# A change to a kernel

A Trainium2 kernel in raw Bass. Each change is traced through the code before it is run; then its result is given, and at the end why.

## The inputs

From the reference program:

~~~python
kernel_name = 'mk_metaformer_d4_conv_nchw256_r4_406051'
~~~

The reference program's inputs, by name, type and shape:

~~~text
x: float32 [8, 64, 16, 16]
L0_conv_Wq: float32 [64, 64]
L0_conv_bq: float32 [64]
L0_conv_Wk: float32 [64, 64]
L0_conv_bk: float32 [64]
L0_conv_Wv: float32 [128, 64]
L0_conv_bv: float32 [128]
L0_conv_Wf: float32 [64, 64]
L0_conv_bf: float32 [64]
L0_conv_bn_gamma: float32 [64]
L0_conv_bn_beta: float32 [64]
L0_conv_bn_mean: float32 [64]
L0_conv_bn_var: float32 [64]
L0_ffn_router_w: float32 [8, 64]
L0_ffn_w1: float32 [8, 64, 64]
L0_ffn_b1: float32 [8, 64]
L0_ffn_w2: float32 [8, 64, 64]
L0_ffn_b2: float32 [8, 64]
L1_conv_qkv_w: float32 [192, 64]
L1_conv_qkv_b: float32 [192]
L1_conv_fc_w: float32 [4, 4]
L1_conv_fc_b: float32 [4]
L1_conv_ln_g: float32 [16]
L1_conv_ln_b: float32 [16]
L1_conv_proj_w: float32 [64, 64]
L1_conv_proj_b: float32 [64]
L1_ffn_gate_w: float32 [64, 16]
L1_ffn_gate_b: float32 [16]
L1_ffn_w1: float32 [16, 64, 128]
L1_ffn_w2: float32 [16, 64, 128]
L1_ffn_w3: float32 [16, 128, 64]
L2_conv_phi_w: float32 [24, 256]
L2_conv_phi_b: float32 [24]
L2_conv_rms_w: float32 [256]
L2_conv_alpha_pre: float32 [1]
L2_conv_alpha_post: float32 [1]
L2_conv_alpha_res: float32 [1]
L2_conv_conv_w: float32 [64, 64, 3, 3]
L2_conv_conv_b: float32 [64]
L2_ffn_router_w: float32 [8, 64]
L2_ffn_w1: float32 [8, 64, 64]
L2_ffn_b1: float32 [8, 64]
L2_ffn_w2: float32 [8, 64, 64]
L2_ffn_b2: float32 [8, 64]
L3_conv_codebook: float32 [256, 64]
L3_ffn_gate_w: float32 [64, 8]
L3_ffn_gate_b: float32 [8]
L3_ffn_W1: float32 [8, 64, 128]
L3_ffn_b1: float32 [8, 128]
L3_ffn_W2: float32 [8, 128, 64]
L3_ffn_b2: float32 [8, 64]
~~~

## The kernel

This version passes the check below. Parts that the changes do not touch are left out, as marked.

~~~python
import concourse.bass as bass
from concourse import mybir
from contextlib import ExitStack
B, C, H, W = 8, 64, 16, 16
P = 128
NT = B * H * W // P
HALF = NT // 2
NPIX = H * W
DILS = (1, 2, 4, 8)
PADX = 8
CODES = 256
EPS_C, EPS_T = 1e-6, 1e-5
MOE = [dict(E=8, D2=64, act="gelu", skip=True, norm=True, swiglu=False),
       dict(E=16, D2=128, act="silu", skip=False, norm=True, swiglu=True),
       dict(E=8, D2=64, act="gelu", skip=True, norm=True, swiglu=False),
       dict(E=8, D2=128, act="gelu", skip=False, norm=False, swiglu=False)]
# ... lines 17 to 36 left out
WSCALE = 64.0
CSCALE = 16.0
SPREAD = [0, 2]
# ... lines 40 to 43 left out
SPLIT_COLS = 512
# ... lines 45 to 52 left out
    at, where = 0, {}
# ... lines 54 to 57 left out
def metaformer(nc: bass.Bass, dram, codebook, out):
    fp32, fp16, i32, u32 = mybir.dt.float32, mybir.dt.float16, mybir.dt.int32, mybir.dt.uint32
# ... lines 60 to 63 left out
    with ctx:
# ... lines 65 to 68 left out
        packs, K = {}, {}
# ... lines 70 to 81 left out
        packs["half"] = sb("pack_half", [P, width], fp16)[:, :]
        for name, (at, rows, cols) in where.items():
            K[name] = packs["half"][0:rows, at:at + cols]
        at, _, cols = where["sel0"]
        K["sel0_rows"] = packs["half"][0:P, at:at + cols]
        WH, WL = {}, {}
        for _, name in SPLIT + [("", "mix"), ("", "projs")]:
# ... lines 89 to 91 left out
        res = sb("res", [P, NT, C])
        base = sb("base", [P, NT, C])
        xn = sb("xn", [P, NT, C])
        xt = sb("xt", [P, NT, 2, C], fp16)
        xs = sb("xs", [P, NT * P], fp16)
        bst = sb("bst", [P, NT, 6])
        mean = sb("mean", [P, NT])
        gap = sb("gap", [P, NT])
        veps = sb("veps", [P, 64])
        rstd = sb("rstd", [P, 64])
        seed = sb("seed", [P, 64], i32)
# ... lines 103 to 128 left out
        stk = q1
# ... lines 130 to 132 left out
        fx = sb("fx", [P, NT, C])
# ... lines 134 to 165 left out
        HIGH_LAG, LAG, PLAIN_LAG = 2, 5, 3
# ... lines 167 to 174 left out
        bank = [ctx.enter_context(nc.psum_tensor(f"bank{i}", [P, 512], fp32)) for i in range(8)]
        loaded = {pk: sem("loaded_" + pk) for pk in packs}
        S = {n: sem(n) for n in (
            "vec_step src_ready high_ready low_ready halves_T chan_act chan_vec weight_scaled weight_high weight_low_pool weight_low_vec "
            "consts_set qkv_out qkv_in sq_ready qk_normed q_T q_chan kv_out kv_sq "
            "norm_begun kvn_out heads_ready gate_out gmax_ready gexp_ready gated wf_in wf_out "
            "logits_out sub_ready exp_ready comb_ready comb_T comb_act comb_vec b2_ready "
            "h_out act_out cb_out weighted out_added routed b2_both acc_copied acc_T skip_added unit_high unit_low_vec unit_low_pool second_out acc_in "
# ... lines 183 to 187 left out
        chunks = 4
        SPL = ["ln0", "ln1", "ln2", "stk", "fln", "ln3", "ln4", "ln5", "ln6", "ln7"]
        TRN = [x for x in SPL if x != "ln4"]
# ... lines 191 to 194 left out
        def added_before(m):
            return chunks * sum(units[a] for a in DIRECT if a < m)
# ... lines 197 to 201 left out
        AFTER_MOE = ("ln2", "ln4", "ln6")
# ... lines 203 to 214 left out
        def _(sp):
# ... lines 216 to 223 left out
        def _(pool):
# ... lines 225 to 231 left out
            def weight_lows(names):
                for name in names:
# ... lines 234 to 236 left out
                    for at in range(0, cols, SPLIT_COLS):
                        part = slice(at, min(at + SPLIT_COLS, cols))
# ... lines 239 to 280 left out
            nc.gpsimd.tensor_tensor(base[:, :, :], base[:, :, :], fx[:, :, :], ALU.add).then_inc(S["conv_added"], 1)
# ... lines 282 to 289 left out
        def _(act):
            for pk in ("c0", "half", "c1", "m0", "l1", "m2", "w2"):
                act.dma_start(packs[pk], dram[pk]).then_inc(loaded[pk], 16)
            def high(name, c, src=xn):
                act.wait_ge(S["src_ready"], chunks * SPL.index(name) + c + 1)
                nc.scalar.activation(xt[:, 4 * c:4 * c + 4, 0, :], src[:, 4 * c:4 * c + 4, :], ACT.Copy)\
                    .then_inc(S["high_ready"], 1)
            def split(name, between=None):
                src = {"stk": stk, "fln": fx}.get(name, xn)
                for c in range(2 if name in AFTER_MOE else 0, chunks):
                    high(name, c, src)
                if between:
                    between()
                if name in TRN:
# ... lines 304 to 309 stand in the diff
                if done >= 2:
                    act.wait_ge(S["acc_T"], done - 1)
                nc.scalar.activation(acc_out[:, c % 2, :], bank[6 + c % 2][:, 0:256], ACT.Copy)\
                    .then_inc(S["acc_copied"], 1)
# ... lines 314 to 316 left out
            def moe(m):
                cfg = MOE[m]
                E = cfg["E"]
                for h in range(2):
                    act.wait_ge(S["sub_ready"], 2 * m + h + 1)
                    t = slice(HALF * h, HALF * h + HALF)
                    nc.scalar.activation(rp[:, t, 0:E], rl[:, t, 0:E], ACT.Exp).then_inc(S["exp_ready"], 1)
                load_table(ACT.Silu if cfg["swiglu"] else ACT.Gelu)
                if m in SPREAD:
                    act.wait_ge(S["comb_T"], 2 * SPREAD.index(m) + 1)
                    nc.scalar.activation(cT[0:2 * E, 0:1024], bank[4][0:2 * E, :].bitcast(fp16), ACT.Copy)\
                        .then_inc(S["comb_act"], 1)
                N = chunks * units[m]
                if m == 3:
                    for k in range(N):
# ... lines 332 to 335 left out
                        for dst, done in ((g, "act_out"), (gh, "unit_high")):
                            nc.scalar.activation(dst[:, n % DEPTH, :], bank[k % 4][:, :], ACT.Gelu,
                                                 bias=K["b1_3"][:, k % units[m]:k % units[m] + 1],
                                                 scale=1 / WSCALE).then_inc(S[done], 1)
# ... lines 340 to 459 left out
        def _(dve):
            V = nc.vector
            steps = [0]
            def seq(ins):
                steps[0] += 1
                ins.then_inc(S["vec_step"], 1)
                dve.wait_ge(S["vec_step"], steps[0])
            def bc(ap, n):
                return ap.unsqueeze(len(ap.shape)).broadcast_to(list(ap.shape) + [n])
            def row(ap, n):
                return ap.unsqueeze(1).broadcast_to([ap.shape[0], n] + list(ap.shape[1:]))
            def rsqrt(dst, src, n):
                bits = seed[:, 0:n]
                seq(V.tensor_scalar(bits, src.bitcast(i32), 1, None, ALU.arith_shift_right))
                seq(V.tensor_scalar(dst.bitcast(i32), bits, -1.0, float(0x5F1FFFF9), ALU.mult, ALU.add))
                tmp, part = bits.bitcast(fp32), step_part[:, 0:n]
                seq(V.scalar_tensor_tensor(tmp, dst, -0.703952253, dst, ALU.mult, ALU.mult))
                seq(V.tensor_tensor(tmp, tmp, src, ALU.mult))
                seq(V.scalar_tensor_tensor(dst, tmp, 1.68191391, dst, ALU.add, ALU.mult))
                V.scalar_tensor_tensor(tmp, dst, -1.0, dst, ALU.mult, ALU.mult)
                seq(V.tensor_scalar_mul(part, dst, 3.0 / 8))
                seq(V.tensor_tensor(tmp, tmp, src, ALU.mult))
                seq(V.scalar_tensor_tensor(tmp, tmp, 10.0 / 3, tmp, ALU.add, ALU.mult))
                seq(V.scalar_tensor_tensor(dst, tmp, 5.0, part, ALU.add, ALU.mult))
            def low(name, c, src=xn):
                t = slice(4 * c, 4 * c + 4)
# ... lines 486 to 576 stand in the diff
                dve.wait_ge(S["vec_step"], steps[0] - 1)
            def routing(m):
                cfg = MOE[m]
                E = cfg["E"]
                rank = row(K["rank8" if E == 8 else "rank16"], HALF)
# ... lines 582 to 595 stand in the diff
                    dve.wait_ge(S["vec_step"], steps[0] - 1 + h)
                    V.tensor_tensor(L, L, bc(d[0], E), ALU.subtract).then_inc(S["sub_ready"], 1)
                for h, (L, _, Kk, _, _) in enumerate(A):
                    dve.wait_ge(S["sub_ready"], 2 * m + h + 1)
                    alternate(V.scalar_tensor_tensor(Kk, L, 0.0, rank, ALU.is_equal, ALU.mult))
                for (_, _, Kk, _, _), d in zip(A, D):
# ... lines 602 to 658 left out
            def moe(m):
                cfg = MOE[m]
                routing(m)
                U = units[m]
                N = chunks * U
# ... lines 664 to 670 left out
            def turned_units(m):
                U, N = units[m], chunks * units[m]
                def residual(c):
                    done = SPREAD.index(m) * chunks + c
# ... lines 675 to 680 left out
                def add_skip(c):
                    t = slice(4 * c, 4 * c + 4)
                    V.tensor_tensor(res[:, t, :], res[:, t, :], xn[:, t, :], ALU.add).then_inc(S["skip_added"], 1)
                for k in range(N):
# ... lines 685 to 708 left out
                    if k == 8:
                        dve.wait_ge(S["acc_in"], SPREAD.index(m) * chunks + 1)
                        for step in range(4):
                            early_norm(step)
                    if k == 12:
                        dve.wait_ge(S["acc_in"], SPREAD.index(m) * chunks + 2)
                        for step in range(4, 8):
                            early_norm(step)
                    if k > 12:
                        for step in range(3 * k - 31, 3 * k - 28):
                            early_norm(step)
# ... lines 720 to 730 stand in the diff
                dve.wait_ge(S["second_out"], first_unit[m] + j + 1)
                if j >= 1:
                    dve.wait_ge(S["out_added"], added_before(m) + j)
                for t in range(4):
                    x = 4 * c + t
                    last = V.scalar_tensor_tensor(res[:, x, :], bank[4 + j % 4][:, 64 * t:64 * t + 64],
                                                  rp[:, x, e:e + 1], res[:, x, :], ALU.mult, ALU.add)
                last.then_inc(S["out_added"], 1)
            def gated_units(m):
                U, N, n0 = units[m], chunks * units[m], first_unit[m]
                for k in range(N + LAG + 1):
                    if k < N:
                        dve.wait_ge(S["act_out"], n0 + k + 1)
# ... lines 744 to 751 stand in the diff
                        early_norm(k - LAG - U)
                    if LAG + 2 * U <= k < LAG + 2 * U + 20:
                        if k == LAG + 2 * U:
                            dve.wait_ge(S["out_added"], added_before(m) + 2 * U)
                        early_norm(k - LAG - 2 * U + 4)
                    if k == LAG + 2 * U + 24:
                        dve.wait_ge(S["src_ready"], chunks * SPL.index(f"ln{2 * m + 2}") + 2)
                        low(f"ln{2 * m + 2}", 0)
# ... lines 760 to 765 stand in the diff
                    if k < N and not low_on_pool(m, k):
                        n = n0 + k
                        dve.wait_ge(S["unit_high"], added_before(m) + k + 1)
                        V.tensor_tensor(gl[:, n % DEPTH, :], g[:, n % DEPTH, :], gh[:, n % DEPTH, :],
                                        ALU.subtract).then_inc(S["unit_low_vec"], 1)
# ... lines 771 to 781 left out
                seq(V.tensor_scalar_mul(projs[:, :], K["projw"], K["lng"]))
# ... lines 783 to 792 left out
            def phi_sums():
                dve.wait_ge(loaded["l2"], 16)
                seq(V.tensor_tensor(phig[:, :, :], K["phi"].rearrange("p (k n) -> p k n", n=4), row(K["rms"], 24),
# ... lines 796 to 802 stand in the diff
                    V.scalar_tensor_tensor(WL[name], K[name], WSCALE, WH[name], ALU.mult, ALU.subtract)\
                        .then_inc(S["weight_low_vec"], 1)
            dve.wait_ge(loaded["c0"], 16)
            for n in range(8):
                dve.wait_ge(S["qkv_out"], n + 1)
                V.scalar_tensor_tensor(qkv[:, 2 * n:2 * n + 2, :],
                                       bank[n % 4][:, :].rearrange("p (t c) -> p t c", c=256), 1 / WSCALE,
                                       row(K["bqkv"], 2), ALU.mult, ALU.add).then_inc(S["qkv_in"], 1)
# ... lines 811 to 866 left out
            xR = K["xR"].rearrange("p (t c) -> p t c", c=C)
            for j in range(2):
                t = slice(8 * j, 8 * j + 8)
                dve.wait_ge(S["wf_out"], j + 1)
# ... lines 871 to 884 stand in the diff
                src = bank[n % 4][:, 0:384].rearrange("p (t c) -> p t c", c=192)
                V.scalar_tensor_tensor(q1[:, t, :], src[:, :, 0:64], 1 / WSCALE, row(K["qkvb"][:, 0:64], 2),
                                       ALU.mult, ALU.add)
                V.scalar_tensor_tensor(kvx[:, 1, PADX + 2 * n:PADX + 2 * n + 2, :, :].rearrange("p t a c -> p t (a c)"),
                                       src[:, :, 64:192], 1 / WSCALE, row(K["qkvb"][:, 64:192], 2), ALU.mult, ALU.add)\
                    .then_inc(S["kv1_in"], 1)
            dve.wait_ge(S["kv1_in"], 8)
            dve.wait_ge(S["pb_out"], 1)
            V.tensor_tensor(pbias[:, :], bank[4][:, 0:64], K["projb"], ALU.add).then_inc(S["pbias_in"], 1)
            dve.wait_ge(S["pads_set"], 8)
            for n, (r, i) in enumerate(LOGIT_ORDER):
                if r != 1:
                    dve.wait_ge(S["shift_in"], 2 * (SHIFTS.index((i, r)) + 1))
# ... lines 898 to 928 left out
            for i in range(4):
# ... lines 930 to 945 left out
                if i == 0:
                    part = tops_mem[:, :].rearrange("p (i s g) -> p i s g", i=4, s=3)
# ... lines 948 to 961 left out
            for c in range(chunks):
                x = slice(4 * c, 4 * c + 4)
                V.tensor_tensor(s3[:, 3, x, :, :], s3[:, 3, x, :, :], bc(total[:, 3, x, :], 8), ALU.mult)\
                    .then_inc(S["src_ready"], 1)
            dve.wait_ge(S["src_ready"], chunks * SPL.index("stk") + chunks)
# ... lines 967 to 989 left out
            for c in range(chunks):
                q = slice(16 * c, 16 * c + 16)
                V.tensor_tensor(f3[:, q, :], f3[:, q, :], bc(rstd[:, q], 16), ALU.mult).then_inc(S["src_ready"], 1)
            dve.wait_ge(S["src_ready"], chunks * SPL.index("fln") + chunks)
            split("fln")
            dve.wait_ge(S["proj_out"], 1)
            for h in range(2):
                t = slice(8 * h, 8 * h + 8)
# ... lines 998 to 1006 stand in the diff
            seq(V.tensor_scalar_mul(pooled[:, :], bank[6][:, P:P + 64], 1.0 / NPIX))
            seq(V.tensor_tensor(cbs[:, :], pooled[:, :], pooled[:, :], ALU.mult))
            seq(V.tensor_reduce(sc[:, 0:1], cbs[:, :], AX, ALU.add))
            seq(V.tensor_scalar(sc[:, 0:1], sc[:, 0:1], 1.0 / 64, 1e-20, ALU.mult, ALU.add))
            rsqrt(sc[:, 1:2], sc[:, 0:1], 1)
            dve.wait_ge(S["norm_out"], 1)
            seq(V.tensor_scalar_mul(code_norm[:, 0, :], bank[1][0:1, 0:CODES], WSCALE ** -2))
            V.scalar_tensor_tensor(code_norm[:, 1, :], bank[1][0:1, 0:CODES], WSCALE ** -2, code_norm[:, 0, :],
                                   ALU.mult, ALU.subtract).then_inc(S["norm_set"], 1)
# ... lines 1016 to 1021 left out
            for step in range(40):
# ... lines 1023 to 1036 left out
                seq(total)
                seq(V.reciprocal(rs4[:, :], rs4[:, :]))
                seq(V.tensor_tensor(v, v, bc(rs4[:, :], 4), ALU.mult))
            seq(V.tensor_reduce(sc[:, 4:5], hx[:, 8:24:5], AX, ALU.add))
# ... lines 1041 to 1049 stand in the diff
                for x in (2 * n, 2 * n + 1):
                    dve.wait_ge(S["nd_ready"], x + 1)
                    V.max(mx8[:, x, :], nd[:, x, :]).then_inc(S["max_ready"], 1)
                for x in (2 * n, 2 * n + 1):
                    dve.wait_ge(S["max_ready"], x + 1)
                    V.max_index(ix8[:, x, :], mx8[:, x, :], nd[:, x, :]).then_inc(S["idx_ready"], 1)
            for c in range(chunks):
                t = slice(4 * c, 4 * c + 4)
                dve.wait_ge(S[f"gathered{c}"], 16 * 4)
# ... lines 1059 to 1069 stand in the diff
            T = nc.tensor
            ident = K["ident"]
            def transposed(name):
                for j in range(2):
                    if name in AFTER_MOE:
                        pe.wait_ge(S["acc_in"], chunks * SPREAD.index(AFTER_MOE.index(name)) + 3 + j)
                    for x in range(8):
                        if x % 4 == 0:
                            pe.wait_ge(S["low_ready"], chunks * SPL.index(name) + 2 * j + x // 4 + 1)
# ... lines 1079 to 1087 stand in the diff
            def keep_warm(n, unused=7):
                for _ in range(n):
                    T.matmul(bank[unused][:, :], xs[:, 0:P], xs[:, 0:512], start=True, stop=True)
            def warm_for_norm(s, n):
                pe.wait_ge(S["norm_begun"], s + 1)
                keep_warm(n, unused=2)
            def split_weights(name):
                if name in POOL_LOWS:
                    pe.wait_ge(S["weight_low_pool"], POOL_LOWS.index(name) + 1)
                else:
                    pe.wait_ge(S["weight_low_vec"], VEC_LOWS.index(name) + 1)
            def moe(m):
                cfg = MOE[m]
                E, U = cfg["E"], units[m]
                sel = K["sel3" if m == 3 else "sel0"]
                N = chunks * U
# ... lines 1104 to 1106 left out
                def first(k):
                    n, c, un = n0 + k, k // U, k % U
                    hb = 2 if cfg["swiglu"] else 4
                    if k >= hb:
                        if m == 3:
                            pe.wait_ge(S["unit_high"], added_before(3) + k - hb + 1)
# ... lines 1113 to 1118 left out
                    for name, dst in names:
                        T.matmul(dst[:, :], WH[name][:, P * un:P * un + P], x, start=True, stop=False)
                        mm = T.matmul(dst[:, :], WL[name][:, P * un:P * un + P], x, start=False, stop=True)
                    mm.then_inc(S["h_out"], 1)
# ... lines 1123 to 1128 left out
                def second(k):
# ... lines 1130 to 1138 left out
                    for part, a in ((gh, 0), (gl, 1)):
# ... lines 1140 to 1142 left out
                        for t in range(4):
                            for b, w in ((0, WH), (1, WL)):
                                mm = T.matmul(out_bank[:, 64 * t:64 * t + 64],
# ... lines 1146 to 1150 left out
                    mm.then_inc(S["second_out"], 1)
                def tile_pairs(ap):
                    return ap.rearrange("p (u h k) -> p h u k", h=2, k=P)
                def turned_second(k):
                    n, c, un = n0 + k, k // U, k % U
                    acc = bank[6 + c % 2]
                    if un == 0:
                        if SPREAD.index(m) * chunks + c >= 2:
                            pe.wait_ge(S["acc_in"], SPREAD.index(m) * chunks + c - 1)
# ... lines 1160 to 1165 left out
                    for h in range(2):
                        mm = T.matmul(acc[64 * h:64 * h + 64, 0:256], K[f"w2_{m}"][:, 64 * un:64 * un + 64],
                                      tile_pairs(gw[:, n % DEPTH, :])[:, h], start=False, stop=(un == U - 1),
                                      skip_group_check=True)
                    mm.then_inc(S["second_out"], 1)
                def turn_back(c):
                    done = SPREAD.index(m) * chunks + c
                    pe.wait_ge(S["acc_copied"], done + 1)
                    for u in range(2):
# ... lines 1175 to 1189 stand in the diff
                if m in SPREAD:
                    for j in range(2):
                        pe.wait_ge(S["comb_ready"], 2 * SPREAD.index(m) + j + 1)
                        for x in range(8):
                            mm = T.transpose(bank[4 + j][0:2 * E, :].bitcast(fp16)[:, P * x:P * x + P],
                                             c2[:, 8 * j + x, 0:2 * E], K["identh"])
                        mm.then_inc(S["comb_T"], 1)
                    keep_warm(6)
                    pe.wait_ge(S["comb_act"], SPREAD.index(m) + 1)
                    pe.wait_ge(S["comb_vec"], SPREAD.index(m) + 1)
                    pe.wait_ge(S["b2_ready"], SPREAD.index(m) + 1)
# ... lines 1201 to 1224 left out
                for k in range(N + LAG):
                    if early_units <= k + ahead < N:
                        first(k + ahead)
                    if k >= LAG:
                        second(k - LAG)
            pe.wait_ge(loaded["half"], 16)
# ... lines 1231 to 1239 stand in the diff
                    mm = project(bank[n % 4][:, 256 * e:256 * e + 256], 2 * n + e, "wqkv")
                mm.then_inc(S["qkv_out"], 1)
            keep_warm(22, unused=5)
            for j in range(4):
                if j % 2 == 0:
                    pe.wait_ge(S["qk_normed"], j // 2 + 1)
                for e in range(2):
                    for h in range(2):
                        tt = 2 * (2 * j + e) + h
                        mm = T.matmul(bank[4][64 * h:64 * h + 64, P * j:P * j + P], qkv[:, tt, 64:128],
                                      qkv[:, tt, 128:256], start=(j == 0 and e == 0), stop=(j == 3 and e == 1),
                                      skip_group_check=True)
            mm.then_inc(S["kv_out"], 1)
            for i in range(HALF):
# ... lines 1254 to 1259 left out
                mm = T.transpose(bank[6 + i // 4][:, P * (i % 4):P * (i % 4) + P],
                                 q1[:, 2 * i:2 * i + 2, :], ident)
                if i % 4 == 3:
                    mm.then_inc(S["q_T"], 1)
            pe.wait_ge(S["q_chan"], 2)
            keep_warm(14, unused=7)
            for n, (bd, b0) in enumerate(((bdg, 2), (bdc, 0))):
                pe.wait_ge(S["heads_ready"], n + 1)
                for j in range(4):
                    mm = T.matmul(bank[b0 + j // 2][:, 256 * (j % 2):256 * (j % 2) + 256], bd[:, j, :, :].rearrange("p a c -> p (a c)"),
                                  qC[:, 2 * j:2 * j + 2, :], start=True, stop=True)
                mm.then_inc(S["gate_out"], 1)
# ... lines 1272 to 1274 left out
            for j in range(2):
                for x in range(8):
                    for h in range(2):
                        q = slice(64 * h, 64 * h + 64)
                        mm = T.matmul(bank[j][q, 64 * x:64 * x + 64],
                                      qkg[q, :, :].rearrange("p j (y x) -> p (j y) x", x=W)[:, :, 8 * j + x],
                                      wfs[q, :], start=True, stop=True, skip_group_check=True)
                mm.then_inc(S["wf_out"], 1)
            warm_for_norm(1, 20)
            transposed("ln1")
            moe(0)
            warm_for_norm(2, 14)
            transposed("ln2")
# ... lines 1288 to 1296 stand in the diff
                    mm = project(bank[n % 4][:, 192 * e:192 * e + 192], 2 * n + e, "qkvw")
                mm.then_inc(S["kv1_out"], 1)
            keep_warm(8, unused=5)
            pe.wait_ge(S["kv1_in"], 8)
            pe.wait_ge(S["pbias_in"], 1)
            for n, (i, r) in enumerate(SHIFTS):
                if n >= 4:
                    pe.wait_ge(S["shift_in"], 2 * (n - 3))
                at = P * (2 * i + r // 2)
                T.matmul(bank[4 + n % 4][:, :], K["shift"][:, at:at + P],
# ... lines 1307 to 1311 left out
            for c in range(8):
                mm = T.matmul(bank[0][:, 0:384], ident, products[:, :, :, c], start=(c == 0), stop=(c == 7))
            mm.then_inc(S["logit_summed"], 1)
            for m in range(9):
                pe.wait_ge(S["value_product"], m + 1)
                for s in range(3):
                    mm = T.matmul(bank[2 + m // 3][:, 0:256], ident, slots[m % 6][:, 256 * s:256 * s + 256],
                                  start=(m % 3 == 0 and s == 0), stop=(m % 3 == 2 and s == 2))
                mm.then_inc(S["tap_row_summed"], 1)
            for name, weight, done in (("stk", "mix", "mix_out"), ("fln", "projs", "proj_out")):
                if name == "stk":
                    keep_warm(8, unused=5)
                else:
# ... lines 1325 to 1332 stand in the diff
            transposed("ln3")
            moe(1)
            warm_for_norm(4, 14)
            pe.wait_ge(S["low_ready"], chunks * SPL.index("ln4") + chunks)
# ... lines 1337 to 1359 left out
            for x in range(NT):
                pe.wait_ge(S["stack_act"], x + 1)
                for x0, x1 in ((max(x - 1, 0), min(x + 2, 8)), (max(x - 1, 8), min(x + 2, NT))):
                    if x0 >= x1:
                        continue
                    dst = bank[x0 // 8][:, 64 * (x0 % 8):64 * (x0 % 8) + 64 * (x1 - x0)]
                    for r in range(3):
                        for w in (WH, WL):
                            taps = w["convw"][:, 192 * r + 64 * (x0 - x + 1):192 * r + 64 * (x1 - x + 1)]
                            mm = T.matmul(dst, stack[:, r, x, :], taps, start=False, stop=(x == NT - 1),
                                          skip_group_check=True)
                if x in (8, NT - 1):
                    mm.then_inc(S["conv_out"], 1)
            warm_for_norm(5, 18)
            transposed("ln5")
# ... lines 1375 to 1384 stand in the diff
                    dst = bank[n % 4][:, 256 * (x % 2):256 * (x % 2) + 256]
                    for a in range(2):
                        T.matmul(dst, minus[:, :], code_norm[:, a, :], start=(a == 0), stop=False)
                    for w in (WH, WL):
                        mm = T.matmul(dst, xs[:, P * x:P * x + P], w["cbT"], start=False, stop=(w is WL))
                mm.then_inc(S["dot_out"], 1)
# ... lines 1391 to 1393 left out
def kernel(**inputs):
# ... lines 1395 to 1410 left out
    for name, src in (("bf", "bf"), ("bng", "bn_gamma"), ("bnb", "bn_beta"), ("bnm", "bn_mean"), ("bnv", "bn_var")):
# ... lines 1412 to 1438 left out
    parts["lnb"] = np.broadcast_to(np.tile(v["L1_conv_ln_b"], 8)[:, None], (P, P))
# ... lines 1440 to 1454 left out
    for name, E, per, size in (("sel0", 8, 2, 1.0), ("sel3", 8, 1, 1.0)):
# ... lines 1456 to 1460 left out
        for name, (at, rows, cols) in where.items():
# ... lines 1462 to 1477 left out
~~~

## The check

Each version is built for the chip and then run in the instruction-level simulator with its race detector on. The run must end, and the outputs must be finite and agree with the reference within bounds. A version can fail by a data race, a semaphore race, a deadlock, NaN or inf, wrong values, a read of memory that it has not written, or a refusal by the build. The simulator fills memory that was never written with NaN and refuses most reads of bytes that still belong to an earlier tile.

## Change 1, to the kernel above

~~~diff
--- before.py
+++ after.py
@@ -304,6 +304,9 @@
                     act.wait_ge(S["halves_T"], 2 * TRN.index(name) + 1)
                     nc.scalar.activation(xs[:, 0:1024], bank[6][:, :].bitcast(fp16), ACT.Copy)\
                         .then_inc(S["chan_act"], 1)
+                    act.wait_ge(S["halves_T"], 2 * TRN.index(name) + 2)
+                    nc.scalar.activation(xs[:, 1536:2048], bank[7][:, 256:512].bitcast(fp16), ACT.Copy)\
+                        .then_inc(S["chan_act"], 1)
             def copy_out(m, c):
                 done = SPREAD.index(m) * chunks + c
                 act.wait_ge(S["second_out"], first_unit[m] + units[m] * (c + 1))
@@ -486,91 +489,123 @@
                 dve.wait_ge(S["high_ready"], chunks * SPL.index(name) + c + 1)
                 V.tensor_tensor(xt[:, t, 1, :], src[:, t, :], xt[:, t, 0, :], ALU.subtract)\
                     .then_inc(S["low_ready"], 1)
+            def channels_in(name):
+                dve.wait_ge(S["halves_T"], 2 * TRN.index(name) + 2)
+                V.tensor_copy(xs[:, 1024:1536], bank[7][:, 0:256].bitcast(fp16)).then_inc(S["chan_vec"], 1)
             def split(name):
-                src = {"stk": stk, "fln": fx}.get(name, xn)
-                for c in range(2 if name in AFTER_MOE else 0, chunks):
-                    low(name, c, src)
-                if name in TRN:
-                    dve.wait_ge(S["halves_T"], 2 * TRN.index(name) + 2)
-                    V.tensor_copy(xs[:, 1024:2048], bank[7][:, :].bitcast(fp16)).then_inc(S["chan_vec"], 1)
-            def stats(src, x0, x1, eps, signal=False):
+                for c in range(chunks):
+                    low(name, c, {"stk": stk, "fln": fx}[name])
+                channels_in(name)
+            def done(ins):
+                steps[0] += 1
+                ins.then_inc(S["vec_step"], 1)
+            def stats(src, x0, x1, signal=False):
                 for x in range(x0, x1):
                     last = V.bn_stats(bst[:, x, :], src[:, x, :])
                     if x == x0 and signal:
                         last.then_inc(S["norm_begun"], 1)
-                seq(last)
-                st, t = bst[:, x0:x1, :], slice(x0, x1)
-                V.tensor_tensor(mean[:, t], st[:, :, 1], st[:, :, 4], ALU.add)
-                V.tensor_tensor(gap[:, t], st[:, :, 1], st[:, :, 4], ALU.subtract)
-                seq(V.tensor_tensor(veps[:, t], st[:, :, 2], st[:, :, 5], ALU.add))
-                V.tensor_scalar_mul(mean[:, t], mean[:, t], 0.5)
-                V.scalar_tensor_tensor(gap[:, t], gap[:, t], 0.25, gap[:, t], ALU.mult, ALU.mult)
-                seq(V.tensor_scalar(veps[:, t], veps[:, t], 1.0 / C, eps, ALU.mult, ALU.add))
-                seq(V.tensor_tensor(veps[:, t], veps[:, t], gap[:, t], ALU.add))
-            def normed(src, x0, x1):
-                seq(V.tensor_tensor(xn[:, x0:x1, :], src[:, x0:x1, :], bc(mean[:, x0:x1], C), ALU.subtract))
-                for x in range(x0, x1, 4):
-                    V.tensor_tensor(xn[:, x:x + 4, :], xn[:, x:x + 4, :], bc(rstd[:, x:x + 4], C), ALU.mult)\
-                        .then_inc(S["src_ready"], 1)
-            def early_norm(step):
-                dve.wait_ge(S["vec_step"], steps[0])
-                t = slice(0, HALF)
+                done(last)
+            def norm_factor(x0, x1, k, eps):
+                t = slice(x0, x1)
                 a, b = bst[:, t, :], veps[:, t]
                 y, tmp, part = rstd[:, t], seed[:, t].bitcast(fp32), step_part[:, t]
-                if step < 8:
-                    last = V.bn_stats(bst[:, step, :], res[:, step, :])
-                elif step == 8:
+                if k == 0:
                     V.tensor_tensor(mean[:, t], a[:, :, 1], a[:, :, 4], ALU.add)
                     V.tensor_tensor(gap[:, t], a[:, :, 1], a[:, :, 4], ALU.subtract)
-                    last = V.tensor_tensor(b, a[:, :, 2], a[:, :, 5], ALU.add)
-                elif step == 9:
+                    done(V.tensor_tensor(b, a[:, :, 2], a[:, :, 5], ALU.add))
+                elif k == 1:
                     V.tensor_scalar_mul(mean[:, t], mean[:, t], 0.5)
                     V.scalar_tensor_tensor(gap[:, t], gap[:, t], 0.25, gap[:, t], ALU.mult, ALU.mult)
-                    last = V.tensor_scalar(b, b, 1.0 / C, EPS_C, ALU.mult, ALU.add)
-                elif step == 10:
-                    last = V.tensor_tensor(b, b, gap[:, t], ALU.add)
-                elif step == 11:
-                    last = V.tensor_scalar(seed[:, t], b.bitcast(i32), 1, None, ALU.arith_shift_right)
-                elif step == 12:
-                    last = V.tensor_scalar(y.bitcast(i32), seed[:, t], -1.0, float(0x5F1FFFF9), ALU.mult, ALU.add)
-                elif step == 13:
-                    last = V.scalar_tensor_tensor(tmp, y, -0.703952253, y, ALU.mult, ALU.mult)
-                elif step == 14:
-                    last = V.tensor_tensor(tmp, tmp, b, ALU.mult)
-                elif step == 15:
-                    last = V.scalar_tensor_tensor(y, tmp, 1.68191391, y, ALU.add, ALU.mult)
-                elif step == 16:
+                    done(V.tensor_scalar(b, b, 1.0 / C, eps, ALU.mult, ALU.add))
+                elif k == 2:
+                    done(V.tensor_tensor(b, b, gap[:, t], ALU.add))
+                elif k == 3:
+                    done(V.tensor_scalar(seed[:, t], b.bitcast(i32), 1, None, ALU.arith_shift_right))
+                elif k == 4:
+                    done(V.tensor_scalar(y.bitcast(i32), seed[:, t], -1.0, float(0x5F1FFFF9), ALU.mult, ALU.add))
+                elif k == 5:
+                    done(V.scalar_tensor_tensor(tmp, y, -0.703952253, y, ALU.mult, ALU.mult))
+                elif k == 6:
+                    done(V.tensor_tensor(tmp, tmp, b, ALU.mult))
+                elif k == 7:
+                    done(V.scalar_tensor_tensor(y, tmp, 1.68191391, y, ALU.add, ALU.mult))
+                elif k == 8:
                     V.scalar_tensor_tensor(tmp, y, -1.0, y, ALU.mult, ALU.mult)
-                    last = V.tensor_scalar_mul(part, y, 3.0 / 8)
-                elif step == 17:
-                    last = V.tensor_tensor(tmp, tmp, b, ALU.mult)
-                elif step == 18:
-                    last = V.scalar_tensor_tensor(tmp, tmp, 10.0 / 3, tmp, ALU.add, ALU.mult)
-                elif step == 19:
-                    last = V.scalar_tensor_tensor(y, tmp, 5.0, part, ALU.add, ALU.mult)
-                elif step < 22:
-                    x = slice(4 * (step - 20), 4 * (step - 20) + 4)
-                    last = V.tensor_tensor(xn[:, x, :], res[:, x, :], bc(mean[:, x], C), ALU.subtract)
+                    done(V.tensor_scalar_mul(part, y, 3.0 / 8))
+                elif k == 9:
+                    done(V.tensor_tensor(tmp, tmp, b, ALU.mult))
+                elif k == 10:
+                    done(V.scalar_tensor_tensor(tmp, tmp, 10.0 / 3, tmp, ALU.add, ALU.mult))
                 else:
-                    x = slice(4 * (step - 22), 4 * (step - 22) + 4)
-                    V.tensor_tensor(xn[:, x, :], xn[:, x, :], bc(rstd[:, x], C), ALU.mult).then_inc(S["src_ready"], 1)
-                    return
-                steps[0] += 1
-                last.then_inc(S["vec_step"], 1)
+                    done(V.scalar_tensor_tensor(y, tmp, 5.0, part, ALU.add, ALU.mult))
+            def norm_tile(src, x):
+                ins = V.tensor_scalar(xn[:, x, :], src[:, x, :], mean[:, x:x + 1], rstd[:, x:x + 1],
+                                      ALU.subtract, ALU.mult)
+                if x % 4 == 3:
+                    ins.then_inc(S["src_ready"], 1)
+            def norm_in_halves(name, src, eps):
+                stats(src, 0, HALF, signal=True)
+                for k in range(12):
+                    if k < HALF:
+                        ins = V.bn_stats(bst[:, HALF + k, :], src[:, HALF + k, :])
+                        if k == HALF - 1:
+                            done(ins)
+                            dve.wait_ge(S["vec_step"], steps[0] - 1)
+                        else:
+                            dve.wait_ge(S["vec_step"], steps[0])
+                    else:
+                        dve.wait_ge(S["vec_step"], steps[0] - 1)
+                        norm_factor(HALF, NT, k - HALF, eps)
+                        dve.wait_ge(S["vec_step"], steps[0] - 1)
+                    norm_factor(0, HALF, k, eps)
+                dve.wait_ge(S["vec_step"], steps[0])
+                for x in range(HALF):
+                    norm_tile(src, x)
+                    dve.wait_ge(S["vec_step"], steps[0])
+                    norm_factor(HALF, NT, 4 + x, eps)
+                dve.wait_ge(S["vec_step"], steps[0])
+                for x in range(HALF, HALF + 4):
+                    norm_tile(src, x)
+                low(name, 0)
+                for x in range(HALF + 4, NT):
+                    norm_tile(src, x)
+                for c in range(1, chunks):
+                    low(name, c)
+                channels_in(name)
+            def early_norm(step, x0=0, x1=HALF):
+                n = x1 - x0
+                dve.wait_ge(S["vec_step"], steps[0])
+                if step < n:
+                    done(V.bn_stats(bst[:, x0 + step, :], res[:, x0 + step, :]))
+                elif step < n + 12:
+                    norm_factor(x0, x1, step - n, EPS_C)
+                else:
+                    x = x0 + 2 * (step - n - 12)
+                    norm_tile(res, x)
+                    norm_tile(res, x + 1)
             def code_distance(h):
                 t = slice(8 * h, 8 * h + 8)
                 dve.wait_ge(S["z_squared"], h + 1)
                 seq(V.tensor_reduce(zz[:, t], fq[:, t, :], AX, ALU.add))
                 V.tensor_scalar_mul(zz[:, t], zz[:, t], -1.0).then_inc(S["zz_ready"], 1)
-            def ln(s, src, eps):
-                x0 = 8 if f"ln{s}" in AFTER_MOE else 0
-                stats(src, x0, NT, eps, signal=True)
-                rsqrt(rstd[:, x0:NT], veps[:, x0:NT], NT - x0)
-                normed(src, x0, NT)
-                dve.wait_ge(S["src_ready"], chunks * SPL.index(f"ln{s}") + chunks)
-                if s == 6:
-                    code_distance(0)
-                split(f"ln{s}")
+            def ln_tail(s, x0):
+                name = f"ln{s}"
+                for k in range(12):
+                    dve.wait_ge(S["vec_step"], steps[0])
+                    norm_factor(x0, NT, k, EPS_C)
+                    if s == 4 and k == 3:
+                        low(name, 2)
+                    if s != 4 and k in (2, 5):
+                        low(name, k // 3)
+                    if s == 6 and k == 8:
+                        code_distance(0)
+                dve.wait_ge(S["vec_step"], steps[0])
+                for x in range(x0, NT):
+                    norm_tile(res, x)
+                for c in range(x0 // 4, chunks):
+                    low(name, c)
+                if name in TRN:
+                    channels_in(name)
             def alternate(ins):
                 steps[0] += 1
                 ins.then_inc(S["vec_step"], 1)
@@ -582,14 +617,14 @@
                 halves = (slice(0, HALF), slice(HALF, NT))
                 A = [[a[:, t, 0:E] for a in (rl, rp, rk, o1, o2)] for t in halves]
                 D = [[a[:, t] for a in rm] for t in halves]
-                dve.wait_ge(S["logits_out"], m + 1)
-                logits = bank[5][:, 0:NT * E].rearrange("p (t e) -> p t e", e=E)
-                for (L, _, _, _, _), t in zip(A, halves):
+                for h, (L, _, _, _, _) in enumerate(A):
+                    dve.wait_ge(S["logits_out"], 2 * m + h + 1)
+                    logits = bank[5 + h][:, 0:HALF * E].rearrange("p (t e) -> p t e", e=E)
                     if f"gb{m}" in K:
-                        alternate(V.scalar_tensor_tensor(L, logits[:, t, :], 1 / WSCALE, row(K[f"gb{m}"], HALF),
+                        alternate(V.scalar_tensor_tensor(L, logits, 1 / WSCALE, row(K[f"gb{m}"], HALF),
                                                          ALU.mult, ALU.add))
                     else:
-                        alternate(V.tensor_scalar_mul(L, logits[:, t, :], 1 / WSCALE))
+                        alternate(V.tensor_scalar_mul(L, logits, 1 / WSCALE))
                 for (L, _, _, _, _), d in zip(A, D):
                     alternate(V.tensor_reduce(d[0], L, AX, ALU.max))
                 for h, ((L, _, _, _, _), d) in enumerate(zip(A, D)):
@@ -720,11 +755,11 @@
                 for step in range(17, 24):
                     early_norm(step)
                 residual(2)
-                dve.wait_ge(S["src_ready"], chunks * SPL.index(f"ln{2 * m + 2}") + 2)
-                low(f"ln{2 * m + 2}", 0)
-                low(f"ln{2 * m + 2}", 1)
+                dve.wait_ge(S["acc_in"], SPREAD.index(m) * chunks + 3)
+                stats(res, 8, 12)
                 residual(3)
                 dve.wait_ge(S["acc_in"], (SPREAD.index(m) + 1) * chunks)
+                stats(res, 12, NT, signal=True)
             def add_output(m, j):
                 U = units[m]
                 c, e = j // U, j % U
@@ -744,8 +779,16 @@
                         V.scalar_tensor_tensor(gw[:, (n0 + k) % DEPTH, :], g[:, (n0 + k) % DEPTH, :], CSCALE / WSCALE,
                                                bank[2 + k % 2][:, :], ALU.mult, ALU.mult).then_inc(S["weighted"], 1)
                     j = k - LAG
+                    if k == LAG + 3 * U:
+                        dve.wait_ge(S["out_added"], added_before(m) + 3 * U)
+                    if N <= k <= N + 3:
+                        early_norm(2 * (k - N) + N - LAG - 3 * U, 8, 12)
                     if 0 <= j < N:
                         add_output(m, j)
+                    if LAG + 3 * U <= k < N:
+                        early_norm(k - LAG - 3 * U, 8, 12)
+                    if N <= k <= N + 2:
+                        early_norm(2 * (k - N) + N - LAG - 3 * U + 1, 8, 12)
                     if LAG + U <= k < LAG + U + 4:
                         if k == LAG + U:
                             dve.wait_ge(S["out_added"], added_before(m) + U)
@@ -760,6 +803,7 @@
                     if k == LAG + 2 * U + 26:
                         low(f"ln{2 * m + 2}", 1)
                 dve.wait_ge(S["out_added"], added_before(m) + N)
+                stats(res, 12, NT, signal=True)
             def plain_units(m):
                 N, n0 = chunks * units[m], first_unit[m]
                 for k in range(N + PLAIN_LAG):
@@ -796,7 +840,7 @@
                                     ALU.mult))
                 V.tensor_reduce(phis[:, :], phig[:, :, :], AX, ALU.add).then_inc(S["phis_ready"], 1)
             dve.wait_ge(loaded["x"], 16)
-            ln(0, K["xT"].rearrange("p (t c) -> p t c", c=C), EPS_C)
+            norm_in_halves("ln0", K["xT"].rearrange("p (t c) -> p t c", c=C), EPS_C)
             def weight_lows(names):
                 for name in names:
                     dve.wait_ge(S["weight_high"], HIGHS.index(name) + 1)
@@ -871,14 +915,10 @@
                 seq(V.tensor_tensor(xn[:, t, :], bank[j][:, :].rearrange("p (t c) -> p t c", c=C),
                                     row(bfs[:, :], 8), ALU.add))
                 seq(V.scalar_tensor_tensor(res[:, t, :], xn[:, t, :], 0.0, xR[:, t, :], ALU.max, ALU.add))
-                stats(res, 8 * j, 8 * j + 8, EPS_T, signal=(j == 1))
-            rsqrt(rstd[:, 0:NT], veps[:, 0:NT], NT)
-            normed(res, 0, NT)
+            norm_in_halves("ln1", res, EPS_T)
             dve.wait_ge(loaded["r"], 16)
-            dve.wait_ge(S["src_ready"], chunks * SPL.index("ln1") + chunks)
-            split("ln1")
             moe(0)
-            ln(2, res, EPS_C)
+            ln_tail(2, 8)
             for n in range(8):
                 t = slice(2 * n, 2 * n + 2)
                 dve.wait_ge(S["kv1_out"], n + 1)
@@ -998,9 +1038,9 @@
                 last = V.scalar_tensor_tensor(res[:, t, :], bank[h][:, :].rearrange("p (x c) -> p x c", c=C),
                                               1 / WSCALE, base[:, t, :], ALU.mult, ALU.add)
             seq(last)
-            ln(3, res, EPS_T)
+            norm_in_halves("ln3", res, EPS_T)
             moe(1)
-            ln(4, res, EPS_C)
+            ln_tail(4, 12)
             V.tensor_reduce(xsum[:, :], xn[:, :, :].rearrange("p x c -> p c x"), AX, ALU.add).then_inc(S["xsum_ready"], 1)
             dve.wait_ge(S["pool_out"], 1)
             V.tensor_scalar_mul(pooledT[:, :], bank[6][0:64, 0:P], 1.0 / NPIX).then_inc(S["poolT_in"], 1)
@@ -1041,9 +1081,9 @@
             seq(V.tensor_scalar_mul(sc[:, 4:5], sc[:, 4:5], 0.25))
             dve.wait_ge(S["conv_added"], 1)
             seq(V.scalar_tensor_tensor(res[:, :, :], xn[:, :, :], sc[:, 4:5], base[:, :, :], ALU.mult, ALU.add))
-            ln(5, res, EPS_T)
+            norm_in_halves("ln5", res, EPS_T)
             moe(2)
-            ln(6, res, EPS_C)
+            ln_tail(6, 8)
             for n in range(HALF):
                 if n == 1:
                     code_distance(1)
@@ -1059,11 +1099,19 @@
                 seq(V.tensor_tensor(zq[:, t, :], zq[:, t, :], xn[:, t, :], ALU.subtract))
                 seq(V.tensor_tensor(zq[:, t, :], zq[:, t, :], xn[:, t, :], ALU.add))
                 seq(V.tensor_tensor(res[:, t, :], res[:, t, :], zq[:, t, :], ALU.add))
-                stats(res, 4 * c, 4 * c + 4, EPS_T, signal=(c == 3))
-            rsqrt(rstd[:, 0:NT], veps[:, 0:NT], NT)
-            normed(res, 0, NT)
-            dve.wait_ge(S["src_ready"], chunks * SPL.index("ln7") + chunks)
-            split("ln7")
+                stats(res, 4 * c, 4 * c + 4, signal=(c == 3))
+                if c == 0:
+                    continue
+                x0 = 0 if c == 1 else 4 * c
+                for k in range(12):
+                    dve.wait_ge(S["vec_step"], steps[0])
+                    norm_factor(x0, 4 * c + 4, k, EPS_T)
+                dve.wait_ge(S["vec_step"], steps[0])
+                for x in range(x0, 4 * c + 4):
+                    norm_tile(res, x)
+                for part in range(x0 // 4, c + 1):
+                    low("ln7", part)
+            channels_in("ln7")
             moe(3)
         @block.tensor
         def _(pe):
@@ -1079,9 +1127,10 @@
                         mm = T.transpose(bank[6 + j][:, :].bitcast(fp16)[:, P * x:P * x + P],
                                          xt[:, 8 * j + x, :, :].rearrange("p a c -> p (a c)"), K["identh"])
                     mm.then_inc(S["halves_T"], 1)
-            def chan_ready(name):
-                pe.wait_ge(S["chan_act"], TRN.index(name) + 1)
-                pe.wait_ge(S["chan_vec"], TRN.index(name) + 1)
+            def chan_ready(name, half):
+                pe.wait_ge(S["chan_act"], 2 * TRN.index(name) + half + 1)
+                if half == 1:
+                    pe.wait_ge(S["chan_vec"], TRN.index(name) + 1)
             def project(dst, x, name):
                 T.matmul(dst, xs[:, P * x:P * x + P], WH[name], start=True, stop=False)
                 return T.matmul(dst, xs[:, P * x:P * x + P], WL[name], start=False, stop=True)
@@ -1175,15 +1224,16 @@
                         mm = T.transpose(bank[6 + c % 2][:, 256 + P * u:256 + P * u + P],
                                          acc_out[:, c % 2, P * u:P * u + P], ident)
                     mm.then_inc(S["acc_T"], 1)
-                chan_ready(f"ln{2 * m + 1}")
                 if m in DIRECT:
                     split_weights(f"w2_{m}")
                 else:
                     split_weights(f"w1_{m}")
                     pe.wait_ge(loaded["w2"], 16)
-                for x in range(NT):
-                    mm = project(bank[5][:, E * x:E * x + E], x, f"rw{m}")
-                mm.then_inc(S["logits_out"], 1)
+                for h in range(2):
+                    chan_ready(f"ln{2 * m + 1}", h)
+                    for x in range(HALF):
+                        mm = project(bank[5 + h][:, E * x:E * x + E], HALF * h + x, f"rw{m}")
+                    mm.then_inc(S["logits_out"], 1)
                 for k in range(early_units):
                     first(k)
                 keep_warm(12)
@@ -1231,9 +1281,10 @@
             for _ in range(16):
                 T.matmul(bank[2][:, 0:3 * P], K["identh"], K["rowshift"], start=True, stop=True)
             transposed("ln0")
-            chan_ready("ln0")
             split_weights("wqkv")
             for n in range(8):
+                if n % 4 == 0:
+                    chan_ready("ln0", n // 4)
                 if n >= 4:
                     pe.wait_ge(S["qkv_in"], n - 3)
                 for e in range(2):
@@ -1288,9 +1339,10 @@
             pe.wait_ge(S["mix_set"], 2)
             T.matmul(bank[4][:, 0:64], K["lnb"][0:64, :], K["projw"][0:64, :], start=True, stop=True)\
                 .then_inc(S["pb_out"], 1)
-            chan_ready("ln2")
             split_weights("qkvw")
             for n in range(8):
+                if n % 4 == 0:
+                    chan_ready("ln2", n // 4)
                 if n >= 4:
                     pe.wait_ge(S["kv1_in"], n - 3)
                 for e in range(2):
@@ -1325,8 +1377,9 @@
                     pe.wait_ge(S["fsq_ready"], 1)
                     keep_warm(12, unused=2)
                 transposed(name)
-                chan_ready(name)
                 for x in range(NT):
+                    if x % 8 == 0:
+                        chan_ready(name, x // 8)
                     mm = project(bank[x // 8][:, 64 * (x % 8):64 * (x % 8) + 64], x, weight)
                 mm.then_inc(S[done], 1)
             warm_for_norm(3, 20)
@@ -1375,10 +1428,11 @@
             moe(2)
             warm_for_norm(6, 14)
             transposed("ln6")
-            chan_ready("ln6")
             split_weights("cbT")
             pe.wait_ge(S["consts_set"], 3)
             for n in range(8):
+                if n % 4 == 0:
+                    chan_ready("ln6", n // 4)
                 if n >= 4:
                     pe.wait_ge(S["nd_ready"], 2 * (n - 3))
                 for x in (2 * n, 2 * n + 1):
~~~

### Trace

1. The diff, in order.
- ACT `split`: a second copy, `bank[7][:, 256:512]` to `xs[:, 1536:2048]`, second `chan_act` increment.
- DVE `channels_in` copies `bank[7][:, 0:256]` to `xs[:, 1024:1536]`; `ln` and `normed` give way to `norm_factor`, `norm_tile`, `norm_in_halves`, `early_norm(x0, x1)`, `ln_tail`.
- Routing: logits in banks 5 and 6, `logits_out` counted twice per moe.
- `turned_units` and `gated_units`: statistics of tiles 8 to 15 taken early, `norm_begun` signalled there.
- Callers for ln0 to ln7; ln7 normalised piecewise.
- PE: `chan_ready(name, half)`, logits in halves.

2. Widths of the copies. 256 fp32 columns bitcast to fp16 give 512, and both `xs` slices are 512 wide. With 0:1024 from bank 6, the three writes cover 0:2048 once. PE half 0 waits `chan_act >= 2T+1`; half 1 waits `2T+2` and `chan_vec >= T+1`. For ln0 that is 1, then 2 and 1; for ln7 (T=8), 17, then 18 and 9. Half 0 reads only columns below 1024, so remaining writes do not touch its bytes.

3. Do ACT and DVE meet in bank 7? Both wait `halves_T >= 2T+2`, and neither waits on the other. ACT reads fp32 columns 256:512 and DVE reads 0:256, all partitions. The bytes are disjoint and both are reads, so there is no ordinary memory race. The Trainium skill's PSUM page says two engines in one bank and quadrant collide even when both read. ACT may still be copying bank 6, but that only shifts its start. This stays open as a bank conflict; whether the checker counts two reads is not settled by the code.

4. Logits. PE writes bank 5 for h=0 and increments; then it waits for half 1 and writes bank 6. Bank 6's transposes were read by ACT's first copy, complete at `chan_act` 2T+1. DVE waits `2m+h+1`: 1, 2 for m=0 and 7, 8 for m=3. Reads of bank 5 and writes of bank 6 fall in different banks. Width is 8*16=128 columns at most.

5. Can a later write reach bank 6 before DVE reads logits? ACT's Exp waits `sub_ready` for both halves, after the logits reads, and ACT's units follow. `second` or `turned_second` needs those units. `first` uses banks 0 to 3, `keep_warm` bank 7, the combine transposes banks 4 and 5. Lines 1201 to 1224 are left out. The printed writers are ordered.

6. `norm_in_halves`. Let the first `done` give s. Trips k=0..6 issue one `bn_stats`, wait for all steps, run factor k. At k=7 `bn_stats` of tile 15 gives s+8; the wait s+7 covers factor 6, and factor 7 gives s+9. At k=8 the wait s+8 covers tile 15's statistics; factor(8,16,0) gives s+10; the wait s+9 covers factor 7. At k=11 the pairing is the same. The final eight factors, 4 to 11, each wait for all steps. No link is short.

7. Does `low` lack a wait on `xn`? It waits `high_ready` for its chunk, and ACT's `high` waits `src_ready` for that chunk, incremented by tile 4c+3. DVE order covers the tiles before that one. The removed `src_ready` wait is therefore supplied through ACT. For `xsum`, `low(ln4, 3)` gives the same chain for the last chunk before the reduction.

8. `gated_units(1)`: units 16, N=64, LAG=5. Tiles 8 to 11 are complete after j=47, added at k=52. At k=53 the wait asks for 48 additions. Trips 53 to 63 run steps 0 to 10. At k=64..67 the first call gives 11, 13, 15, 17 and the second at 64..66 gives 12, 14, 16. All 18 steps occur in order. The older half's steps 20 to 23 run at k=53..56, so `src_ready` gets its first two increments at 54 and 56 and its third at 67. The `low` calls at 61 and 63 keep their chunks.

9. `turned_units`: early steps with n=8 are 8+12+4=24, matching calls up to 23. Tiles 8 to 11 are read after `acc_in` +3, and 12 to 15 after +4. In `ln_tail`, k=2 and 5 call `low` 0 and 1; ln4 instead calls 2 at k=3 and 3 at the end. Each name gets four low increments.

10. Is `norm_begun` complete? ln0, ln1, ln3 and ln5 signal in `norm_in_halves`; ln2 and ln6 in `turned_units`, ln4 in `gated_units`, ln7 at c=3. That is eight, one each, so `warm_for_norm` counts hold.

11. Could `code_distance(0)` at k=8 hang? It needs `z_squared >= 1` while tiles 8 to 15 of ln6 are not normalised. The producer is left out; a per-half producer needs only chunks 0 and 1, already signalled. No printed line closes a cycle.

12. ln7: c=1 factors tiles 0 to 7, c=2 tiles 8 to 11, c=3 the last four. Each `xn` slice is overwritten after its own zq additions are sequenced. The order of `src_ready` is 1, 2, 3, 4. ACT's place for `high` of ln7 is not printed.

13. Operands: `tensor_scalar` with two `[P, 1]` fp32 pointers is legal on VectorE, and the scalars share a dtype. The value (x-mean)*rstd is the same as in the two former operations. `step_part` and `seed` slices up to 16 lie in what `rsqrt` already used.

14. Weighing: the counts, orders and values close. The riskiest access is the shared read of bank 7. By bytes it is two disjoint reads, each ordered after the transposes by `halves_T`, and PE rewrites the bank only after `chan_ready` half 1. The forecast is a pass, with a bank conflict as the main alternative.

Verdict before the run: it passes the check (chance of passing: 60 in 100).

### Result

The version failed with a data race.

~~~text
PsumBankConflict: PSUM bank conflict (core 0): Activation READ(bank7) and the earlier DVE READ(bank7) both use PSUM bank 7, partitions 0-31, and nothing orders them: the earlier instruction is DVE instruction #71 and engine Activation is only synchronized with DVE instructions through #70.
Prior Instruction I-1351 : DVE TensorCopy wait:S[halves_T]>=2 out=[dt.float16@xs_set+1024:[[2048, 128], [1, 512]]] in=[dt.float16@bank7_set:[[1024, 128], [1, 512]]]  update:S[chan_vec]++1
Current Instruction I-370 : ACT Activation wait:S[halves_T]>=2 out=[dt.float16@xs_set+1536:[[2048, 128], [1, 512]]] in=[dt.float16@bank7_set+512:[[1024, 128], [1, 512]], 0, 1, 0] func=ActivationFunctionType.Copy  update:S[chan_act]++1
~~~

## Trying a fix

Step 3 left this open. DVE #71, I-1351, and ACT I-370 both wait only `halves_T` >= 2; the checker counts two reads. ACT needs a wait on `chan_vec`, which DVE's copy increments. No second printed ACT and DVE pair has the slip.

~~~diff
--- before.py
+++ after.py
@@ -306,4 +306,5 @@
                         .then_inc(S["chan_act"], 1)
                     act.wait_ge(S["halves_T"], 2 * TRN.index(name) + 2)
+                    act.wait_ge(S["chan_vec"], TRN.index(name) + 1)
                     nc.scalar.activation(xs[:, 1536:2048], bank[7][:, 256:512].bitcast(fp16), ACT.Copy)\
                         .then_inc(S["chan_act"], 1)
~~~

Each name in `TRN` increments `chan_vec` once, so `T + 1` orders ACT's read after DVE's for all nine names. No cycle arises: `channels_in` waits only for `halves_T`, whose chunks ACT has already served, and later `chan_vec` increments follow the counted ones in DVE order. The two half-width copies stay. The remaining risk is a second fault hidden in the reordered normalisation or in users of bank 6 on left-out lines. Chance of passing: 77 in 100.

The patched version passed the check.

The run confirms that ordering ACT's read of bank 7 after DVE's removes the conflict, and the feared second fault did not show; the patched version was not run on a chip. The patch cures the fault. Both half-width copies stay, but their overlap on bank 7 is given up. The wait could also stand in `channels_in`, on `chan_act` at `2 * TRN.index(name) + 2`, with DVE reading second.

## Why change 1 failed

The deciding rule is the PSUM page's in the Trainium skill: two engines may not access one bank and 32-partition quadrant together, and neither disjoint columns nor two reads are exempt. Before the change, the channel copies of `split` kept the engines apart: ACT's copy read only bank 6 and DVE's only bank 7.

A chip would be harmed when the reads overlap: the page measured ACT and DVE reads raising `PSUM_COLLISION`, with colliding readers mostly getting wrong data. This kernel on a chip: not run.

The trace in hindsight. Step 3 found the exact pair, stated that "neither waits on the other" and cited the page's rule that two reads collide. It then left the place open because "whether the checker counts two reads is not settled by the code". The check's wording names a data race but not a PSUM bank conflict, so how the checker treats the pair was not printed. The page's rule was enough to count the pair as a fault.

Step 14 is the false step. It called the accesses "two disjoint reads, each ordered after the transposes by `halves_T`" and let that outweigh the risk. That wait orders each reader after the writer and says nothing between the readers. The remark in step 3 that ACT may still be copying bank 6 gives a likely delay, not an order.

The patched version passed with the counts of steps 2, 4, 6 and 8 unchanged, and those counts hold when recounted, taking 16 units in step 8 as that step does.

To carry over. When a PSUM evacuation is divided between ACT and DVE, check that the two parts lie in different banks or quadrants, or that one copy waits for the other. A shared wait on the producer and disjoint columns do not order two readers.
